# A change to a kernel

A Trainium2 kernel in raw Bass. Each change is traced through the code before it is run; then its result is given, and at the end why.

## The inputs

The reference program's inputs, by name, type and shape:

~~~text
L0_attn_x: float32 [1, 2048, 128]
L0_attn_phazor_init_re: float32 [128]
L0_attn_phazor_init_im: float32 [128]
L0_attn_phazor_angle: float32 [128]
L0_attn_ln_minus_ln_phazor_abs: float32 [128]
L0_attn_last_conv_re: float32 [128]
L0_attn_last_conv_im: float32 [128]
L0_attn_ln_phazor_scale: float32 [128]
L0_ffn_W_r: float32 [128, 128]
L0_ffn_W_k: float32 [128, 128]
L0_ffn_W_v: float32 [128, 128]
L0_ffn_mu_r: float32 [128]
L0_ffn_mu_k: float32 [128]
L1_attn_norm_g: float32 [128]
L1_attn_norm_b: float32 [128]
L1_attn_f_Win: float32 [512, 128]
L1_attn_f_convw: float32 [256, 1, 4]
L1_attn_f_convb: float32 [256]
L1_attn_f_Wx: float32 [40, 256]
L1_attn_f_Wdt: float32 [256, 8]
L1_attn_f_bdt: float32 [256]
L1_attn_f_Alog: float32 [256, 16]
L1_attn_f_D: float32 [256]
L1_attn_f_Wout: float32 [128, 256]
L1_attn_b_Win: float32 [512, 128]
L1_attn_b_convw: float32 [256, 1, 4]
L1_attn_b_convb: float32 [256]
L1_attn_b_Wx: float32 [40, 256]
L1_attn_b_Wdt: float32 [256, 8]
L1_attn_b_bdt: float32 [256]
L1_attn_b_Alog: float32 [256, 16]
L1_attn_b_D: float32 [256]
L1_attn_b_Wout: float32 [128, 256]
L1_ffn_ln1_g: float32 [128]
L1_ffn_ln1_b: float32 [128]
L1_ffn_ln2_g: float32 [128]
L1_ffn_ln2_b: float32 [128]
L1_ffn_wq: float32 [128, 128]
L1_ffn_bq: float32 [128]
L1_ffn_wk: float32 [128, 128]
L1_ffn_bk: float32 [128]
L1_ffn_wv: float32 [128, 128]
L1_ffn_bv: float32 [128]
L1_ffn_wo: float32 [128, 128]
L1_ffn_bo: float32 [128]
L1_ffn_gate_w: float32 [128, 8]
L1_ffn_gate_b: float32 [8]
L1_ffn_w1: float32 [8, 128, 512]
L1_ffn_b1: float32 [8, 512]
L1_ffn_w2: float32 [8, 512, 128]
L1_ffn_b2: float32 [8, 128]
~~~

## The kernel

This version passes the check below. Parts that the changes do not touch are left out, as marked.

~~~python
from contextlib import ExitStack
import numpy as np
import concourse.bass as bass
from concourse import mybir
F32 = mybir.dt.float32
BF16 = mybir.dt.bfloat16
I32 = mybir.dt.int32
ALU = mybir.AluOpType
ACT = mybir.ActivationFunctionType
AX = mybir.AxisListType
P = 128
T = 2048
NT = T // P
CH = 512
NCH = T // CH
TPC = CH // P
# ... lines 17 to 20 left out
NH, HD = 16, 8
NE, NF = 8, 512
NFB = NF // P
DI, NS, KC, DR = 256, 16, 4, 8
# ... lines 25 to 44 left out
def layer0_stage(nc, S, dr):
    with ExitStack() as ctx:
        def sb(name, shape, dt=F32):
            return ctx.enter_context(nc.sbuf_tensor(name, shape, dt))
        def sem(name):
            return S.enter_sem(nc, name)
        X = sb("l0_x", [P, NT, P])
        XN = sb("l0_xn", [P, NT, P])
# ... lines 53 to 74 left out
        W = sb("l0_w", [P, 3, P])
# ... lines 76 to 79 left out
        banks = S.banks
        x_in = [sem(f"l0_x_in{q}") for q in range(4)]
        vec_in, w_in = sem("l0_vec_in"), sem("l0_w_in")
        pool_c, dve_c, act_c = sem("l0_pool_chain"), sem("l0_dve_chain"), sem("l0_act_chain")
# ... lines 84 to 122 left out
        def _(act):
# ... lines 124 to 146 left out
            act.activation(rstd[:, :], lnv[:, :], ACT.Exp, scale=-0.5).then_inc(rstd1_ready, 1)
# ... lines 148 to 150 left out
            act.activation(rstd2[:, :], lnv[:, :], ACT.Exp, scale=-0.5).then_inc(rstd2_ready, 1)
            for c in range(NCH):
                act.wait_ge(xh_psum, 2 * c + 1)
                act.activation(S.xh[:, 0, c * CH:(c + 1) * CH], banks[c][:, :], ACT.Copy).then_inc(act_c, 1)
                act.wait_ge(xh_psum, 2 * c + 2)
                act.activation(S.xh[:, 1, T - (c + 1) * CH:T - c * CH], banks[4 + c][:, :], ACT.Copy).then_inc(act_c, 1)
        @block.vector
        def _(dve):
            count = [0]
            def link(ins):
                count[0] += 1
                ins.then_inc(dve_c, 1)
                dve.wait_ge(dve_c, count[0])
# ... lines 164 to 167 left out
            for q in range(4):
                dve.wait_ge(x_in[q], 16)
                for i in range(4 * q, 4 * q + 4):
                    last = dve.bn_stats(st6[:, i, :], X[:, i, :])
# ... lines 172 to 177 left out
            for i in range(NT):
                dve.tensor_scalar(XN[:, i, :], X[:, i, :], mv[:, i, 0:1], rstd[:, i:i + 1],
                                  ALU.subtract, ALU.mult).then_inc(xn_ready, 1)
# ... lines 181 to 184 left out
            link(dve.tensor_tensor(turns[:, :], turns[:, :], whole[:, :], ALU.subtract))
            link(dve.tensor_scalar(p_re[:, :], turns[:, :], 0.25, None, ALU.add))
            link(dve.tensor_scalar(p_im[:, :], p_re[:, :], ROUND, -ROUND, ALU.add, ALU.add))
            dve.sem_inc(turn_ready, 1)
            link(dve.tensor_tensor(whole[:, :], p_re[:, :], p_im[:, :], ALU.subtract))
            dve.sem_inc(turn_ready, 1)
# ... lines 191 to 201 left out
            dve.tensor_tensor(in_re, tmp1, tmp2, ALU.subtract)
# ... lines 203 to 219 left out
            dve.tensor_tensor_scan(turns[:, :], r_abs.to_broadcast([P, T]), p_re[:, :], in_re, ALU.mult, ALU.add)
            link(dve.tensor_tensor_scan(whole[:, :], r_abs.to_broadcast([P, T]), p_im[:, :], in_im,
# ... lines 222 to 224 left out
            link(dve.tensor_tensor(s_mix[:, :], p_re[:, :], p_im[:, :], ALU.subtract))
            for c in range(NCH):
                sl = slice(c * CH, (c + 1) * CH)
# ... lines 228 to 232 left out
            for c in range(NCH):
                dve.wait_ge(back_done, c + 1)
                link(dve.tensor_tensor(X[:, TPC * c:TPC * (c + 1), :], X[:, TPC * c:TPC * (c + 1), :],
                                       banks[c][:, :].rearrange("p (i d) -> p i d", d=P), ALU.add))
                for i in range(TPC * c, TPC * (c + 1)):
                    last = dve.bn_stats(st6[:, i, :], X[:, i, :])
# ... lines 239 to 244 left out
            for i in range(NT):
                last = dve.tensor_scalar(S.xn1[:, i, :], X[:, i, :], mv[:, i, 0:1], rstd[:, i:i + 1],
                                         ALU.subtract, ALU.mult)
# ... lines 248 to 250 left out
            dve.sem_inc(w2_ready, 1)
            link(dve.tensor_tensor(S.res[:, :, :], X[:, :, :], S.xn1[:, :, :], ALU.add))
# ... lines 253 to 256 left out
        def _(pe):
            pe.wait_ge(ident_ready, 2)
            for i in range(NT):
                pe.wait_ge(xn_ready, i + 1)
                mm = pe.transpose(banks[i // TPC][:, P * (i % TPC):P * (i % TPC + 1)], XN[:, i, :], ident_w[:, :])
                if i % TPC == TPC - 1:
                    mm.then_inc(xT_psum, 1)
# ... lines 264 to 283 left out
            for c in range(NCH):
                pe.wait_ge(mix_ready, c + 1)
                for i in range(TPC * c, TPC * (c + 1)):
                    mm = pe.transpose(banks[c][:, P * (i % TPC):P * (i % TPC + 1)],
                                      s_mix[:, P * i:P * (i + 1)], ident_w[:, :])
                mm.then_inc(back_done, 1)
            pe.wait_ge(w2_ready, 1)
            for c in range(NCH):
                pe.wait_ge(xh_ready, TPC * (c + 1))
                for i in range(TPC):
                    mm = pe.transpose(banks[c][:, P * i:P * (i + 1)], XN[:, TPC * c + i, :], ident_w[:, :])
                mm.then_inc(xh_psum, 1)
                for i in range(TPC):
                    k = TPC - 1 - i
                    mm = pe.matmul(banks[4 + c][:, P * k:P * (k + 1)], XN[:, TPC * c + i, :], S.flip[:, :],
                                   start=True, stop=True)
                mm.then_inc(xh_psum, 1)
NG = 4
HG = NH // NG
DQ = 9 * HD
DM = DQ + 3
VW = 32
def attention_prep_stage(nc, S, dr):
    with ExitStack() as ctx:
        def sb(name, shape, dt=F32):
            return ctx.enter_context(nc.sbuf_tensor(name, shape, dt))
        def sem(name):
            return S.enter_sem(nc, name)
        W = sb("ap_w", [P, 3, P])
# ... lines 313 to 316 left out
        banks = S.banks
        w_in, dve_c = sem("ap_w_in"), sem("ap_dve_chain")
        ones_ready, ones_in = sem("ap_ones_ready"), sem("ap_ones_in")
        hn_ready, qk_psum, v_psum = sem("ap_hn"), sem("ap_qk_psum"), sem("ap_v_psum")
        f_ready, hi_ready, v_ready = sem("ap_f"), sem("ap_hi"), sem("ap_v")
        rem1_ready, parts_ready = sem("ap_rem1"), sem("ap_parts_ready")
        stored = [sem("ap_stored_q"), sem("ap_stored_k")]
        block = ctx.enter_context(nc.Block())
        def V(name):
            return S.vec[:, VCOL[name]:VCOL[name] + 1]
        @block.sync
        def _(sp):
            for i, n in enumerate(("wq", "wk", "wv")):
# ... lines 330 to 343 stand in the diff
        @block.scalar
        def _(act):
            for w, bias in enumerate(("bq", "bk")):
                if w:
                    act.wait_ge(parts_ready, w)
                    act.wait_ge(stored[0], 16)
                for c in range(NCH):
                    act.wait_ge(qk_psum, NCH * w + c + 1)
                    act.activation(rem[:, c * CH:(c + 1) * CH], banks[4 * w + c][:, :], ACT.Identity,
                                   bias=V(bias)).then_inc(f_ready, 1)
                act.wait_ge(f_ready, NCH * (w + 1))
                act.activation(parts[:, 0, :], rem[:, :], ACT.Copy).then_inc(hi_ready, 1)
        @block.vector
        def _(dve):
            count = [0]
            def link(ins):
                count[0] += 1
                ins.then_inc(dve_c, 1)
                dve.wait_ge(dve_c, count[0])
            link(dve.tensor_copy(S.identb[:, :], S.ident[:, :]))
            dve.tensor_scalar(hn[:, :], S.xh[:, 0, :], V("ln1_g"), V("ln1_b"), ALU.mult, ALU.add).then_inc(hn_ready, 1)
            for w in range(2):
                dve.wait_ge(hi_ready, w + 1)
                link(dve.tensor_tensor(rem[:, :], rem[:, :], parts[:, 0, :], ALU.subtract))
                link(dve.tensor_copy(parts[:, 1, :], rem[:, :]))
                dve.tensor_tensor(parts[:, 2, :], rem[:, :], parts[:, 1, :], ALU.subtract).then_inc(parts_ready, 1)
            dve.wait_ge(w_in, 64)
            for c in range(NCH):
                dve.wait_ge(v_psum, c + 1)
                for i in range(TPC):
                    dve.tensor_tensor(S.v[:, :, TPC * c + i, :],
                                      banks[c][:, P * i:P * (i + 1)].rearrange("p (g d) -> p g d", g=NG),
                                      bv[:, :].rearrange("p (g d) -> p g d", g=NG), ALU.add).then_inc(v_ready, 1)
        @block.tensor
        def _(pe):
# ... lines 379 to 383 left out
                              start=True, stop=True).then_inc(qk_psum, 1)
            pe.wait_ge(f_ready, NCH)
            for c in range(NCH):
                for i in range(TPC):
                    t = TPC * c + i
                    mm = pe.matmul(banks[c][:, P * i:P * (i + 1)], hn[:, P * t:P * (t + 1)], W[:, 2, :],
                                   start=True, stop=True)
                mm.then_inc(v_psum, 1)
def attention_stage(nc, S, dr):
    with ExitStack() as ctx:
        def sb(name, shape, dt=F32):
# ... lines 395 to 636 stand in the diff
        def sb(name, shape, dt=F32):
            return ctx.enter_context(nc.sbuf_tensor(name, shape, dt))
        def sem(name):
            return S.enter_sem(nc, name)
        W = sb("ao_w", [P, P])
        bo = sb("ao_bo", [P, P])
        oT = sb("ao_oT", [P, T])
        nat = sb("ao_nat", [P, NT, P])
        w_in, oT_psum, oT_ready, proj_done, dve_c = (sem("ao_w_in"), sem("ao_oT_psum"), sem("ao_oT_ready"),
                                                     sem("ao_proj"), sem("ao_dve_chain"))
        nat_ready = sem("ao_nat_ready")
        banks = S.banks
        block = ctx.enter_context(nc.Block())
# ... lines 650 to 655 left out
        def _(act):
            for c in range(NCH):
                act.wait_ge(oT_psum, c + 1)
                act.activation(oT[:, c * CH:(c + 1) * CH], banks[c][:, :], ACT.Copy).then_inc(oT_ready, 1)
        @block.tensor
        def _(pe):
            for c in range(NCH):
                pe.wait_ge(nat_ready, c + 1)
                for i in range(TPC):
                    mm = pe.transpose(banks[c][:, P * i:P * (i + 1)], nat[:, TPC * c + i, :], S.ident[:, :])
                mm.then_inc(oT_psum, 1)
            pe.wait_ge(w_in, 32)
            for c in range(NCH):
                pe.wait_ge(oT_ready, c + 1)
                for i in range(TPC):
                    t = TPC * c + i
                    mm = pe.matmul(banks[4 + c][:, P * i:P * (i + 1)], oT[:, P * t:P * (t + 1)], W[:, :],
                                   start=True, stop=True)
                mm.then_inc(proj_done, 1)
        @block.vector
        def _(dve):
            for c in range(NCH):
                tiles = slice(TPC * c, TPC * (c + 1))
                dve.tensor_copy(nat[:, tiles, :].rearrange("p i (g d) -> p g i d", g=NG),
                                S.v[:, :, tiles, :]).then_inc(nat_ready, 1)
            dve.wait_ge(w_in, 32)
            for c in range(NCH):
                x2 = S.xn1[:, TPC * c:TPC * (c + 1), :]
                r = S.res[:, TPC * c:TPC * (c + 1), :]
                dve.wait_ge(proj_done, c + 1)
                dve.tensor_tensor(x2, x2, banks[4 + c][:, :].rearrange("p (i d) -> p i d", d=P), ALU.add).then_inc(dve_c, 1)
                dve.wait_ge(dve_c, 3 * c + 1)
                dve.tensor_tensor(x2, x2, bo[:, :].unsqueeze(1).to_broadcast([P, TPC, P]), ALU.add).then_inc(dve_c, 1)
                dve.wait_ge(dve_c, 3 * c + 2)
                dve.tensor_tensor(r, r, x2, ALU.add).then_inc(dve_c, 1)
def attention(nc, S, dr):
    with ExitStack() as ctx:
        S.qk_dram = [nc.dram_tensor(f"{n}_parts", [3, P, T], BF16).ap() for n in "qk"]
# ... lines 694 to 701 stand in the diff
                S.end_stage(nc)
            attention_stage(nc, S, dr)
            S.end_stage(nc)
        attention_out_stage(nc, S, dr)
        S.end_stage(nc)
BC = 2 * NS
BC3 = 3 * BC
def mamba_prep_stage(nc, S, dr, d):
    name = "fb"[d]
    with ExitStack() as ctx:
        def sb(n, shape, dt=F32):
            return ctx.enter_context(nc.sbuf_tensor(f"mp{name}_{n}", shape, dt))
        def sem(n):
            return S.enter_sem(nc, f"mp{name}_{n}")
# ... lines 716 to 724 left out
        banks, lo4, hi4 = S.banks, S.psum[:, 0:T], S.psum[:, T:2 * T]
        w_load = sem("w_load")
        pad_ready, xm_ready, dve_c, act_c, pool_c = sem("pad"), sem("xm_r"), sem("dve_chain"), sem("act_chain"), sem("pool_chain")
        u_psum, u_out, z_psum, z_out = sem("u_psum"), sem("u_out"), sem("z_psum"), sem("z_out")
        conv_ready, u_ready = sem("conv"), sem("u_ready")
        xd_psum, hi_ready, dtr_ready, split_done = sem("xd_psum"), sem("hi"), sem("dtr_r"), sem("split")
        dt_psum, relu_ready, soft_ready, aexp_ready = sem("dt_psum"), sem("relu"), sem("soft"), sem("aexp")
        exp_ready = sem("exp_ready")
        block = ctx.enter_context(nc.Block())
# ... lines 734 to 742 left out
        def _(pool):
            pool.memset(up[:, :, 0:KC - 1], 0.0).then_inc(pad_ready, 1)
            if d == 0:
                pool.memset(S.sel[:, :], 0.0).then_inc(pool_c, 1)
                sel = S.sel[:, :].rearrange("k (j m) -> k j m", m=P)
                for r in range(3):
                    pool.wait_ge(pool_c, r + 1)
                    pool.affine_select(out=sel, in_=sel, compare_op=ALU.not_equal, fill=1.0, base=-BC * r,
                                       pattern=[[-1, BC], [0, P]], channel_multiplier=1).then_inc(pool_c, 1)
        @block.scalar
        def _(act):
            for b in range(NB):
                act.wait_ge(u_psum, b + 1)
                act.activation(up[:, b, KC - 1:KC - 1 + T], (lo4, hi4)[b], ACT.Copy).then_inc(u_out, 1)
# ... lines 757 to 763 left out
            act.activation(dtr[BC3:BC3 + DR, :], S.psum[BC3:BC3 + DR, 0:T], ACT.Copy).then_inc(dtr_ready, 1)
            act.wait_ge(dtr_ready, 1)
            act.activation(S.bc[:, :], S.psum[0:BC3, 0:T], ACT.Copy).then_inc(hi_ready, 1)
            a0 = VCOL[f"{name}_Alog0_0"]
            act.activation(S.aneg[:, :], S.vec[:, a0:a0 + NB * NS], ACT.Exp).then_inc(aexp_ready, 1)
# ... lines 769 to 772 left out
            for b in range(NB):
                sf = soft[:, b, 0:T]
                act.wait_ge(act_c, b + 1)
                act.activation(sf, sf, ACT.Exp, scale=-1.0).then_inc(exp_ready, 1)
# ... lines 777 to 781 left out
        def _(dve):
            count = [0]
            def link(ins):
                count[0] += 1
                ins.then_inc(dve_c, 1)
                dve.wait_ge(dve_c, count[0])
            dve.tensor_scalar(xm[:, :], S.xh[:, d, :], V("norm_g"), V("norm_b"), ALU.mult, ALU.add).then_inc(xm_ready, 1)
            for b in range(NB):
                link(dve.tensor_scalar(S.diag[:, b, :], S.ident[:, :], V(f"{name}_D{b}"), None, ALU.mult))
# ... lines 791 to 804 left out
            link(dve.tensor_tensor(rem[0:BC3, :], S.psum[0:BC3, 0:T], S.bc[:, :], ALU.subtract))
            dve.tensor_copy(S.bc[BC:2 * BC, :], rem[BC:2 * BC, :])
            link(dve.tensor_copy(mid[2 * BC:BC3, :], rem[2 * BC:BC3, :]))
            dve.tensor_tensor(S.bc[2 * BC:BC3, :], rem[2 * BC:BC3, :], mid[2 * BC:BC3, :],
                              ALU.subtract).then_inc(split_done, 1)
# ... lines 810 to 821 left out
        def _(pe):
            pe.wait_ge(w_load, 48)
            pe.wait_ge(xm_ready, 1)
            for which, done, free in ((0, u_psum, None), (1, z_psum, u_out)):
                for b in range(NB):
                    if free is not None:
                        pe.wait_ge(free, b + 1)
                    for c in range(NCH):
                        col = DI * which + P * b
                        mm = pe.matmul(banks[4 * b + c], w_in_sb[:, col:col + P], xm[:, c * CH:(c + 1) * CH],
                                       start=True, stop=True)
                    mm.then_inc(done, 1)
            pe.wait_ge(z_out, 1)
            pe.wait_ge(u_ready, NB)
            for c in range(NCH):
                for b in range(NB):
                    mm = pe.matmul(banks[c][0:BC3 + DR, :], w_x[:, b, :], S.u[:, b, c * CH:(c + 1) * CH],
                                   start=(b == 0), stop=(b == NB - 1))
            mm.then_inc(xd_psum, 1)
            pe.wait_ge(dtr_ready, 1)
            pe.wait_ge(z_out, NB)
            for b in range(NB):
                if b:
                    pe.wait_ge(split_done, 1)
                for c in range(NCH):
                    mm = pe.matmul(banks[(4, 0)[b] + c], w_dt[BC3:BC3 + DR, P * b:P * (b + 1)],
                                   dtr[BC3:BC3 + DR, c * CH:(c + 1) * CH], start=True, stop=True)
                mm.then_inc(dt_psum, 1)
def mamba_scan_stage(nc, S, dr, d):
    name = "fb"[d]
    with ExitStack() as ctx:
        def sb(n, shape, dt=F32):
            return ctx.enter_context(nc.sbuf_tensor(f"ms{name}_{n}", shape, dt))
        def sem(n):
            return S.enter_sem(nc, f"ms{name}_{n}")
# ... lines 857 to 864 left out
        block = ctx.enter_context(nc.Block())
        def cols(k):
            return slice((k // NS) * CH, (k // NS + 1) * CH)
        @block.scalar
        def _(act):
            for k in range(NK):
                n = k % NS
                for b in range(NB):
                    if k >= 1:
                        act.wait_ge(scanned, NB * (k - 1) + b + 1)
                    act.activation(decay[b], S.dt[:, b, cols(k)], ACT.Exp,
                                   scale=S.aneg[:, NS * b + n:NS * b + n + 1]).then_inc(decay_ready, 1)
# ... lines 877 to 879 left out
                act.activation(crow[:, k % 2, :], c_bank[k % 2], ACT.Copy).then_inc(c_copied, 1)
# ... lines 881 to 916 left out
        def _(pe):
# ... lines 918 to 929 left out
            for k in range(NK):
# ... lines 931 to 938 left out
                for b in range(NB):
                    pe.wait_ge(weighted, NB * k + b + 1)
                    mm = pe.matmul(y_bank[b], S.ident[:, :], hc[:, k % 2, b, :], start=False, stop=(n == NS - 1))
                mm.then_inc(summed, 1)
def mamba_out_stage(nc, S, dr, d):
    name = "fb"[d]
    with ExitStack() as ctx:
        def sem(n):
            return S.enter_sem(nc, f"mo{name}_{n}")
        w_out = ctx.enter_context(nc.sbuf_tensor(f"mo{name}_w", [P, NB, P], F32))
        nat = ctx.enter_context(nc.sbuf_tensor(f"mo{name}_nat", [P, NCH, CH], F32))
        w_load, out_psum, nat_ready, turned, added = sem("w_load"), sem("psum"), sem("nat_ready"), sem("turned"), sem("added")
        banks = S.banks
# ... lines 952 to 957 left out
        def _(pe):
            pe.wait_ge(w_load, 16)
            for c in range(NCH):
                for i in range(TPC):
                    t = TPC * c + i
                    for b in range(NB):
                        mm = pe.matmul(banks[c][:, P * i:P * (i + 1)], S.zs[:, b, P * t:P * (t + 1)], w_out[:, b, :],
# ... lines 965 to 988 left out
def mamba(nc, S, dr):
    with ExitStack() as ctx:
        def sb(n, shape, dt=F32):
            return ctx.enter_context(nc.sbuf_tensor(f"m_{n}", shape, dt))
        S.u, S.zs, S.dt, S.dtu = (sb(n, [P, NB, T]) for n in ("u", "zs", "dt", "dtu"))
        S.bc = sb("bc", [BC3, T], BF16)
        S.sel = sb("sel", [BC3, BC * P], BF16)
        S.aneg = sb("aneg", [P, NB * NS])
        S.diag = sb("diag", [P, NB, P])
# ... lines 998 to 1006 left out
def moe_prep_stage(nc, S, dr):
    with ExitStack() as ctx:
        def sb(n, shape, dt=F32):
            return ctx.enter_context(nc.sbuf_tensor(f"xp_{n}", shape, dt))
        def sem(n):
            return S.enter_sem(nc, f"xp_{n}")
# ... lines 1013 to 1019 left out
        banks = S.banks
        w_load, rank_ready, dve_c, act_c = sem("w_load"), sem("rank"), sem("dve_chain"), sem("act_chain")
# ... lines 1022 to 1036 left out
        def _(act):
# ... lines 1038 to 1041 left out
            for c in range(NCH):
                act.wait_ge(xn_psum, c + 1)
                act.activation(S.hn2[:, c * CH:(c + 1) * CH], banks[c], ACT.Identity, bias=V("ln2_b"),
                               scale=V("ln2_g")).then_inc(hn_ready, 1)
# ... lines 1046 to 1109 left out
def moe_stage(nc, S, dr):
    with ExitStack() as ctx:
        def sb(n, shape, dt=F32):
            return ctx.enter_context(nc.sbuf_tensor(f"xe_{n}", shape, dt))
        def sem(n):
            return S.enter_sem(nc, f"xe_{n}")
        w1, w2, b1 = sb("w1", [P, 2, NF]), sb("w2", [P, 2, NFB, P]), sb("b1", [P, 2, NFB])
        mid = sb("mid", [P, 2, NFB, CH])
        banks = S.banks
# ... lines 1119 to 1124 left out
            def load(e, par):
                sp.dma_start(w1[:, par, :], dr["w1"][bass.ds(e, 1)].rearrange("o h f -> h (o f)")).then_inc(w_load[par], 16)
                sp.dma_start(w2[:, par, :, :], dr["w2"][bass.ds(e, 1)].rearrange("o (b p) h -> p (o b) h", p=P))\
                    .then_inc(w_load[par], 16)
                sp.dma_start(b1[:, par, :], dr["b1"][bass.ds(e, 1)].rearrange("o p b -> p (o b)")).then_inc(w_load[par], 16)
# ... lines 1130 to 1190 left out
def moe(nc, S, dr):
    with ExitStack() as ctx:
        S.hn2 = ctx.enter_context(nc.sbuf_tensor("x_hn2", [P, T], F32))
        S.oh = ctx.enter_context(nc.sbuf_tensor("x_oh", [P, NT, NE], F32))
# ... lines 1195 to 1198 left out
def build(nc, dr, out, upto=9):
    with ExitStack() as ctx:
        S = Shared()
        S.sems = []
        S.ident = ctx.enter_context(nc.sbuf_tensor("ident", [P, P], F32))
        S.flip = ctx.enter_context(nc.sbuf_tensor("flip", [P, P], F32))
        S.vec = ctx.enter_context(nc.sbuf_tensor("vec", [P, NV], F32))
        S.res = ctx.enter_context(nc.sbuf_tensor("res", [P, NT, P], F32))
        S.xn1 = ctx.enter_context(nc.sbuf_tensor("xn1", [P, NT, P], F32))
        S.xh = ctx.enter_context(nc.sbuf_tensor("xh", [P, 2, T], F32))
        psum = ctx.enter_context(nc.psum_tensor("psum", [P, 8 * CH], F32))
        S.psum = psum
        S.banks = [psum[:, i * CH:(i + 1) * CH] for i in range(8)]
        S.sc01, S.sc23 = psum[:, 0:2 * CH], psum[:, 2 * CH:4 * CH]
# ... lines 1213 to 1270 left out
~~~

## The check

Each version is built for the chip and then run in the instruction-level simulator with its race detector on. The run must end, and the outputs must be finite and agree with the reference within bounds. A version can fail by a data race, a semaphore race, a deadlock, NaN or inf, wrong values, a read of memory that it has not written, or a refusal by the build. The simulator fills memory that was never written with NaN and refuses most reads of bytes that still belong to an earlier tile. The race detector takes semaphore waits and drains, with what follows from them, as order. Queue order serves between TensorE's matmuls and transposes, except in the row-tile case below; on another engine it does not order a compute instruction's write after an earlier compute instruction's read, whatever the distance. It also counts as data races, when nothing orders them, two engines on one PSUM bank and 32-partition quadrant, reads included; two matmuls from different row tiles of one tiling mode into one bank and quadrant; and two Pool instructions in which different Q7 cores both read or both write the same 16 partitions, the cores being counted from each operand's start partition. A wait on an engine's compute instruction covers its earlier compute instructions. Most reads of SBUF or PSUM bytes last written under another tensor's name are refused, padding included.

## Change 1, to the kernel above

~~~diff
--- before.py
+++ after.py
@@ -330,14 +330,14 @@
                 sp.dma_start(W[:, i, :], dr[n]).then_inc(w_in, 16)
             sp.dma_start(bv[:, :], dr["bv"]).then_inc(w_in, 16)
             sp.wait_ge(ones_ready, 1)
-            for g in range(NG):
-                sp.dma_start(S.ks[DQ:DM, HG * g * T:HG * (g + 1) * T].rearrange("r (h t) -> r h t", t=T),
+            for buf in range(2):
+                sp.dma_start(S.ks[DQ:DM, buf, :].rearrange("r (h t) -> r h t", t=T),
                              S.ones[0:3, :].unsqueeze(1).to_broadcast([3, HG, T])).then_inc(ones_in, 16)
             for w in range(2):
                 sp.wait_ge(parts_ready, w + 1)
                 sp.dma_start(S.qk_dram[w].rearrange("i f t -> f i t"), parts[:, :, :]).then_inc(stored[w], 16)
                 sp.wait_ge(stored[w], 16)
-            sp.wait_ge(ones_in, 16 * NG)
+            sp.wait_ge(ones_in, 16 * 2)
         @block.gpsimd
         def _(pool):
             pool.memset(S.ones[:, :], 1.0).then_inc(ones_ready, 1)
@@ -395,242 +395,279 @@
             return ctx.enter_context(nc.sbuf_tensor(name, shape, dt))
         def sem(name):
             return S.enter_sem(nc, name)
-        vg = sb("at_vg", [P, NT, HG, VW])
+        NSTEP = NG * NCH
+        NU = NSTEP * NT
+        JOBS = 2 * TPC * NCH
+        LEAD = 10
+        ROWS = HG * TPC
+        HALF = 8 * HD
+        vg = sb("at_vg", [P, 2, NT, HG, VW])
         probs = sb("at_probs", [P, 2, 2, 2 * CH])
         osb = sb("at_osb", [P, CH])
-        ROWS = HG * TPC
-        NMAX = ROWS * NCH
-        PER = NMAX // NT
-        LEAD = 8 * PER
-        TURN = (NMAX - LEAD) // PER
-        mpart = sb("at_mpart", [P, ROWS, NCH])
-        mx = sb("at_mx", [P, HG, TPC])
+        mpart = sb("at_mpart", [P, 2, HG, TPC, NCH])
+        mneg = sb("at_mneg", [P, HG, TPC])
         mrem = sb("at_mrem", [P, HG, TPC])
         m3 = sb("at_m3", [P, HG, 3, TPC], BF16)
         mrow = sb("at_mrow", [3 * ROWS, P], BF16)
         rden = sb("at_rden", [P, TPC, HG])
         s_banks = [[S.banks[0], S.banks[1]], [S.banks[2], S.banks[3]]]
         s_pair = S.sc01, S.sc23
-        o_bank, t_bank, m_bank = S.banks[4], S.banks[5], [S.banks[6], S.banks[7]]
-        t_bf = t_bank.bitcast(BF16)
-        q_in = [sem(f"at_q_in{g}") for g in range(NG)]
-        k_in = [sem(f"at_k_in{g}") for g in range(NG)]
+        o_bank, ring = S.banks[4], S.banks[5:8]
+        loaded = [sem(f"at_loaded{g}") for g in range(NG)]
         mrow_in = sem("at_mrow_in")
-        dve_c, pool_c, sp_c, pe_c = (sem(f"at_{n}_chain") for n in ("dve", "pool", "sp", "pe"))
-        max_scores, max_free = sem("at_max_scores"), sem("at_max_free")
-        m3_ready, mT_psum, mrow_ready = sem("at_m3"), sem("at_mT"), sem("at_mrow_ready")
-        scores = sem("at_scores")
-        probs_ready, probs_free = sem("at_probs_ready"), sem("at_probs_free")
-        vg_ready = sem("at_vg_ready")
-        o_copied, o_turned, o_normed = sem("at_o_copied"), sem("at_o_turned"), sem("at_o_normed")
+        ring_full, ring_free = sem("at_ring_full"), sem("at_ring_free")
+        neg_ready, split, m3_ready, mrow_ready = sem("at_neg"), sem("at_split"), sem("at_m3"), sem("at_mrow_ready")
+        scores, probs_ready, weighed = sem("at_scores"), sem("at_probs_ready"), sem("at_weighed")
+        vg_clear, vg_ready = sem("at_vg_clear"), sem("at_vg_ready")
+        o_copied, rden_ready, o_normed = sem("at_o_copied"), sem("at_rden_ready"), sem("at_o_normed")
         block = ctx.enter_context(nc.Block())
-        HT = HG * T
-        NSTEP = NG * NCH
-        assert NCH == 4
-        def group_of(s):
-            return (s >> 2) & 3
-        def chunk_of(s):
-            return s & 3
+        LOADS = 3 * (2 * HG + HG)
+        MT_AT, OT_AT = 13, 3
+        def head(g, j):
+            return slice(j * T, (j + 1) * T)
+        class Ring:
+            def __init__(self):
+                self.used = 0
+            def take(self):
+                self.used += 1
+                return self.used - 1
+        def pair_job(n):
+            s, m = divmod(n, JOBS)
+            jp, rest = divmod(m, TPC * NCH)
+            i, kc = divmod(rest, NCH)
+            return s, jp, i, kc
+        def jobs_beside(u, half):
+            n = JOBS + LEAD + 2 * u + half
+            return [n] if n < NSTEP * JOBS else []
+        turned_at, uses = {}, 2 * (JOBS + LEAD) + 1
+        for u in range(NU):
+            s, kt = divmod(u, NT)
+            uses += 2 * len(jobs_beside(u, 0))
+            if s and kt == OT_AT:
+                uses += 1
+                turned_at[s - 1] = uses
+            uses += s + 1 < NSTEP and kt == MT_AT
+            uses += 2 * len(jobs_beside(u, 1))
         @block.sync
         def _(sp):
-            def load(g):
-                for h in range(HG * g, HG * (g + 1)):
+            def load(g, j):
+                h, buf = HG * g + j, g % 2
+                for i in range(3):
+                    rows = slice(3 * HD * i, 3 * HD * (i + 1))
+                    sp.dma_start(S.qs[rows, buf, head(g, j)],
+                                 S.qk_dram[0][i:i + 1, HD * h:HD * (h + 1), :].to_broadcast([3, HD, T]))\
+                        .then_inc(loaded[g], 16)
+                    sp.dma_start(S.ks[rows, buf, head(g, j)],
+                                 S.qk_dram[1][:, HD * h:HD * (h + 1), :]).then_inc(loaded[g], 16)
+                if j % 2:
                     for i in range(3):
-                        rows = slice(3 * HD * i, 3 * HD * (i + 1))
-                        sp.dma_start(S.qs[rows, h * T:(h + 1) * T],
-                                     S.qk_dram[0][i:i + 1, HD * h:HD * (h + 1), :].to_broadcast([3, HD, T]))\
-                            .then_inc(q_in[g], 16)
-                        sp.dma_start(S.ks[rows, h * T:(h + 1) * T],
-                                     S.qk_dram[1][:, HD * h:HD * (h + 1), :]).then_inc(k_in[g], 16)
+                        n = 3 if i < 2 else 2
+                        rows = slice(64 + 3 * HD * i, 64 + 3 * HD * i + n * HD)
+                        sp.dma_start(S.qm[rows, buf, head(g, j // 2)],
+                                     S.qk_dram[0][i:i + 1, HD * h:HD * (h + 1), :].to_broadcast([n, HD, T]))\
+                            .then_inc(loaded[g], 16)
+                        sp.dma_start(S.km[rows, buf, head(g, j // 2)],
+                                     S.qk_dram[1][0:n, HD * h:HD * (h + 1), :]).then_inc(loaded[g], 16)
             def place_max(s):
                 sp.wait_ge(mrow_ready, s + 1)
-                sp.sem_inc(sp_c, 1)
+                g, c = divmod(s, NCH)
                 for j in range(HG):
-                    sp.dma_start(S.qs[DQ:DM, bass.ds(group_of(s) * HT + chunk_of(s) * CH + j * T, CH)]
+                    sp.dma_start(S.qs[DQ:DM, g % 2, j * T + c * CH:j * T + (c + 1) * CH]
                                  .rearrange("r (i p) -> r i p", p=P),
                                  mrow[3 * TPC * j:3 * TPC * (j + 1), :]).then_inc(mrow_in, 16)
-            load(0)
+            for j in range(HG):
+                load(0, j)
             place_max(0)
-            for g in range(1, NG):
-                load(g)
-            with sp.Fori(1, NSTEP) as s:
+            for j in range(HG):
+                load(1, j)
+            for s in range(1, NSTEP):
                 place_max(s)
+                g, c = divmod(s, NCH)
+                if 1 <= g < NG - 1 and c < 2:
+                    sp.wait_ge(scores, 2 * NT * NCH * g)
+                    load(g + 1, 2 * c)
+                    load(g + 1, 2 * c + 1)
             sp.wait_ge(mrow_in, 16 * HG * NSTEP)
         @block.gpsimd
         def _(pool):
-            pool.memset(vg[:, :, :, :], 0.0).then_inc(pool_c, 1)
-            pool.wait_ge(pool_c, 1)
-            pool.memset(vg[:, :, :, HD:HD + 1], 1.0).then_inc(pool_c, 1)
-            pool.wait_ge(pool_c, 2)
-            with pool.Fori(0, NG) as g:
-                pool.wait_ge(probs_free, g * (NCH * NT) + 2)
-                pool.sem_inc(pool_c, 1)
-                pool.tensor_copy(vg[:, :, :, 0:HD],
-                                 S.v[:, bass.ds(g, 1), :, :].rearrange("p o i (j d) -> p (o i) j d", d=HD))\
-                    .then_inc(vg_ready, 1)
+            pool.memset(vg[:, :, :, :, :], 0.0).then_inc(vg_clear, 1)
+            pool.wait_ge(vg_clear, 1)
+            pool.memset(vg[:, :, :, :, HD:HD + 1], 1.0).then_inc(vg_clear, 1)
+            pool.wait_ge(vg_clear, 2)
+            def values(g):
+                if g >= 2:
+                    pool.wait_ge(weighed, NCH * NT * (g - 1))
+                pool.tensor_copy(vg[:, g % 2, :, :, 0:HD],
+                                 S.v[:, g, :, :].rearrange("p i (j d) -> p i j d", d=HD)).then_inc(vg_ready, 1)
+            def split_max(s):
+                pool.wait_ge(neg_ready, s + 1)
+                if s:
+                    pool.wait_ge(mrow_ready, s)
+                pool.tensor_copy(m3[:, :, 0, :], mneg[:, :, :]).then_inc(split, 1)
+                pool.wait_ge(split, 3 * s + 1)
+                pool.tensor_tensor(mrem[:, :, :], mneg[:, :, :], m3[:, :, 0, :], ALU.subtract).then_inc(split, 1)
+                pool.wait_ge(split, 3 * s + 2)
+                pool.tensor_copy(m3[:, :, 1, :], mrem[:, :, :]).then_inc(split, 1)
+                pool.wait_ge(split, 3 * s + 3)
+                pool.tensor_tensor(m3[:, :, 2, :], mrem[:, :, :], m3[:, :, 1, :], ALU.subtract).then_inc(m3_ready, 1)
+            values(0)
+            values(1)
+            for s in range(NSTEP):
+                split_max(s)
+                g, c = divmod(s, NCH)
+                if c == 1 and 1 <= g < NG - 1:
+                    values(g + 1)
         @block.scalar
         def _(act):
-            with act.Fori(0, NSTEP) as s:
-                for kt in range(NT):
-                    act.wait_ge(probs_free, s * NT + (kt + 1))
-                    for p in range(2):
-                        act.wait_ge(scores, s * (2 * NT) + (2 * kt + p + 1))
-                        act.activation(probs[:, kt % 2, p, :], s_pair[p], ACT.Exp,
-                                       scale=float(HD) ** -0.5).then_inc(probs_ready, 1)
+            for u in range(NU):
+                s, kt = divmod(u, NT)
+                if u >= 2:
+                    act.wait_ge(weighed, u - 1)
+                for p in range(2):
+                    act.wait_ge(scores, 2 * u + p + 1)
+                    act.activation(probs[:, u % 2, p, :], s_pair[p], ACT.Exp, scale=float(HD) ** -0.5).then_inc(probs_ready, 1)
+                if s and kt == 0:
+                    act.wait_ge(weighed, u)
+                    if s >= 2:
+                        act.wait_ge(ring_full, turned_at[s - 2])
+                    act.activation(osb[:, :], o_bank, ACT.Copy).then_inc(o_copied, 1)
+            act.wait_ge(weighed, NU)
+            act.wait_ge(ring_full, turned_at[NSTEP - 2])
+            act.activation(osb[:, :], o_bank, ACT.Copy).then_inc(o_copied, 1)
         @block.vector
         def _(dve):
-            def maxima(s, lo, hi):
-                for m in range(lo, min(hi, NMAX)):
-                    row, kc = divmod(m, NCH)
-                    dve.wait_ge(max_scores, s * NMAX + (m + 1))
-                    dve.reduce_max(mpart[:, row, kc:kc + 1], m_bank[m % 2], AX.X).then_inc(max_free, 1)
-            def split_max(s):
-                dve.wait_ge(max_free, s * NMAX + (NMAX + 2))
-                dve.tensor_reduce(mx[:, :, :].rearrange("p j i -> p (j i)"), mpart[:, :, :], AX.X, ALU.max).then_inc(dve_c, 1)
-                dve.wait_ge(dve_c, s * 6 + 1)
-                dve.tensor_scalar(mrem[:, :, :], mx[:, :, :], -1.0, None, ALU.mult).then_inc(dve_c, 1)
-                dve.wait_ge(dve_c, s * 6 + 2)
-                dve.tensor_copy(m3[:, :, 0, :], mrem[:, :, :]).then_inc(dve_c, 1)
-                dve.wait_ge(dve_c, s * 6 + 3)
-                dve.tensor_tensor(mrem[:, :, :], mrem[:, :, :], m3[:, :, 0, :], ALU.subtract).then_inc(dve_c, 1)
-                dve.wait_ge(dve_c, s * 6 + 4)
-                dve.tensor_copy(m3[:, :, 1, :], mrem[:, :, :]).then_inc(dve_c, 1)
-                dve.wait_ge(dve_c, s * 6 + 5)
-                dve.tensor_tensor(m3[:, :, 2, :], mrem[:, :, :], m3[:, :, 1, :], ALU.subtract).then_inc(dve_c, 1)
-                dve.wait_ge(dve_c, s * 6 + 6)
-                dve.sem_inc(m3_ready, 1)
-            def place_rows(s, first=False):
-                if not first:
-                    dve.wait_ge(mrow_in, s * (16 * HG))
-                dve.wait_ge(mT_psum, s + 1)
-                dve.tensor_copy(mrow[:, :], t_bf[0:3 * ROWS, 0:P]).then_inc(mrow_ready, 1)
-            def take_out(s):
-                dve.wait_ge(probs_free, s * NT + (NT + 2))
-                dve.tensor_copy(osb[:, :], o_bank).then_inc(o_copied, 1)
+            r = Ring()
+            def maxima(n):
+                s, jp, i, kc = pair_job(n)
+                for b in range(2):
+                    x = r.take()
+                    dve.wait_ge(ring_full, x + 1)
+                    if s >= 2 and i == 0 and kc == 0:
+                        dve.wait_ge(neg_ready, s - 1)
+                    dve.reduce_max(mpart[:, s % 2, 2 * jp + b, i, kc:kc + 1], ring[x % 3], AX.X).then_inc(ring_free, 1)
+                if n % JOBS == JOBS - 1:
+                    dve.wait_ge(ring_free, r.used)
+                    if s:
+                        dve.wait_ge(m3_ready, s)
+                    dve.tensor_reduce(mneg[:, :, :].rearrange("p j i -> p (j i)"),
+                                      mpart[:, s % 2, :, :, :].rearrange("p j i c -> p (j i) c"),
+                                      AX.X, ALU.max, negate=True).then_inc(neg_ready, 1)
+            def place_rows(s):
+                x = r.take()
+                dve.wait_ge(ring_full, x + 1)
+                if s:
+                    dve.wait_ge(mrow_in, 16 * HG * s)
+                dve.tensor_copy(mrow[:, :], ring[x % 3].bitcast(BF16)[0:3 * ROWS, 0:P]).then_inc(mrow_ready, 1)
+                dve.sem_inc(ring_free, 1)
             def norm_out(s):
-                dve.wait_ge(o_turned, s + 1)
-                turned = t_bank.rearrange("p (i j c) -> p i j c", i=TPC, c=VW)
-                dve.reciprocal(rden[:, :, :], turned[:, :, :, HD]).then_inc(o_normed, 1)
-                dve.wait_ge(o_normed, s * 2 + 3)
-                width = TPC * HG * HD
-                dve.tensor_tensor(S.v.rearrange("p g i c -> p (g i c)")[:, bass.ds(s * width, width)]
-                                  .rearrange("p (i j d) -> p i j d", i=TPC, d=HD),
+                x = r.take()
+                g, c = divmod(s, NCH)
+                dve.wait_ge(ring_full, x + 1)
+                turned = ring[x % 3].rearrange("p (i j c) -> p i j c", i=TPC, c=VW)
+                if s:
+                    dve.wait_ge(o_normed, s)
+                dve.reciprocal(rden[:, :, :], turned[:, :, :, HD]).then_inc(rden_ready, 1)
+                dve.wait_ge(rden_ready, s + 1)
+                dve.tensor_tensor(S.v[:, g, TPC * c:TPC * (c + 1), :].rearrange("p i (j d) -> p i j d", d=HD),
                                   turned[:, :, :, 0:HD], rden[:, :, :].unsqueeze(3).to_broadcast([P, TPC, HG, HD]),
                                   ALU.mult).then_inc(o_normed, 1)
-                dve.wait_ge(o_normed, s * 2 + 4)
-            def step(s, first=False, ahead=2):
-                for kt in range(NT):
-                    if not first and kt == 1:
-                        take_out(s - 1)
-                    if ahead >= 1 and kt == TURN:
-                        split_max(s + 1)
-                    if ahead >= 1 and kt == TURN + 2:
-                        place_rows(s + 1)
-                    if ahead >= 1 and kt < TURN:
-                        maxima(s + 1, LEAD + PER * kt, LEAD + PER * (kt + 1))
-                    if ahead >= 2 and kt >= TURN:
-                        maxima(s + 2, PER * (kt - TURN), PER * (kt - TURN + 1))
-                    if not first and kt == 3:
-                        norm_out(s - 1)
-            dve.sem_inc(max_free, 2)
-            dve.sem_inc(o_copied, 1)
-            dve.sem_inc(o_normed, 2)
-            maxima(0, 0, NMAX)
-            split_max(0)
-            maxima(1, 0, PER)
-            place_rows(0, first=True)
-            maxima(1, PER, LEAD)
-            step(0, first=True)
-            with dve.Fori(1, NSTEP - 2) as s:
-                step(s)
-            step(NSTEP - 2, ahead=1)
-            step(NSTEP - 1, ahead=0)
-            take_out(NSTEP - 1)
+                dve.wait_ge(o_normed, s + 1)
+                dve.sem_inc(ring_free, 1)
+            for n in range(JOBS):
+                maxima(n)
+            place_rows(0)
+            for n in range(JOBS, JOBS + LEAD):
+                maxima(n)
+            for u in range(NU):
+                s, kt = divmod(u, NT)
+                for n in jobs_beside(u, 0):
+                    maxima(n)
+                if s and kt == OT_AT:
+                    norm_out(s - 1)
+                if s + 1 < NSTEP and kt == MT_AT:
+                    place_rows(s + 1)
+                for n in jobs_beside(u, 1):
+                    maxima(n)
             norm_out(NSTEP - 1)
         @block.tensor
         def _(pe):
-            def maxima(s, lo, hi):
-                heads, queries = group_of(s) * HT, group_of(s) * HT + chunk_of(s) * CH
-                for m in range(lo, min(hi, NMAX)):
-                    row, kc = divmod(m, NCH)
-                    j, i = divmod(row, TPC)
-                    pe.wait_ge(max_free, s * NMAX + (m + 1))
-                    pe.matmul(m_bank[m % 2], S.qs[0:DQ, bass.ds(queries + (j * T + i * P), P)],
-                              S.ks[0:DQ, bass.ds(heads + (j * T + kc * CH), CH)], start=True, stop=True)\
-                        .then_inc(max_scores, 1)
-            def turn_max(n):
-                pe.wait_ge(m3_ready, n)
-                pe.sem_inc(pe_c, 1)
-                pe.transpose(t_bf[0:3 * ROWS, 0:P], m3[:, :, :, :].rearrange("p j r i -> p (j r i)"),
-                             S.identb[:, :]).then_inc(mT_psum, 1)
-            def score(s, kt, p, b):
-                heads, queries = group_of(s) * HT, group_of(s) * HT + chunk_of(s) * CH
-                if b == 0:
-                    pe.wait_ge(probs_ready, s * (2 * NT) + (2 * kt + p + 1))
-                j = 2 * p + b
-                mm = pe.matmul(s_banks[p][b], S.ks[0:DM, bass.ds(heads + (j * T + kt * P), P)],
-                               S.qs[0:DM, bass.ds(queries + j * T, CH)], start=True, stop=True)
-                if b:
-                    mm.then_inc(scores, 1)
-            def weigh(s, kt):
+            r = Ring()
+            def maxima(n):
+                s, jp, i, kc = pair_job(n)
+                g, c = divmod(s, NCH)
+                buf = g % 2
+                x, y = r.take(), r.take()
+                if y >= 3:
+                    pe.wait_ge(ring_free, y - 2)
+                q = slice(2 * jp * T + c * CH + i * P, 2 * jp * T + c * CH + (i + 1) * P)
+                k = slice(2 * jp * T + kc * CH, 2 * jp * T + (kc + 1) * CH)
+                pe.matmul(ring[x % 3], S.qs[0:HALF, buf, q], S.ks[0:HALF, buf, k], start=True, stop=True)\
+                    .then_inc(ring_full, 1)
+                q = slice(jp * T + c * CH + i * P, jp * T + c * CH + (i + 1) * P)
+                k = slice(jp * T + kc * CH, jp * T + (kc + 1) * CH)
+                pe.matmul(ring[y % 3], S.qm[64:64 + HALF, buf, q], S.km[64:64 + HALF, buf, k], start=True, stop=True)\
+                    .then_inc(ring_full, 1)
+            def turn_max(s):
+                x = r.take()
+                pe.wait_ge(m3_ready, s + 1)
+                pe.wait_ge(ring_free, x - 2)
+                pe.transpose(ring[x % 3].bitcast(BF16)[0:3 * ROWS, 0:P], m3[:, :, :, :].rearrange("p j r i -> p (j r i)"),
+                             S.identb[:, :]).then_inc(ring_full, 1)
+            def turn_out(s):
+                x = r.take()
+                pe.wait_ge(o_copied, s + 1)
+                pe.wait_ge(ring_free, x - 2)
+                for i in range(TPC):
+                    mm = pe.transpose(ring[x % 3][:, P * i:P * (i + 1)], osb[:, P * i:P * (i + 1)], S.ident[:, :])
+                mm.then_inc(ring_full, 1)
+            def score(u, p):
+                s, kt = divmod(u, NT)
+                g, c = divmod(s, NCH)
+                if u:
+                    pe.wait_ge(probs_ready, 2 * u + p - 1)
+                for b in range(2):
+                    j = 2 * p + b
+                    mm = pe.matmul(s_banks[p][b], S.ks[0:DM, g % 2, j * T + kt * P:j * T + (kt + 1) * P],
+                                   S.qs[0:DM, g % 2, j * T + c * CH:j * T + (c + 1) * CH], start=True, stop=True)
+                mm.then_inc(scores, 1)
+            def weigh(u):
+                s, kt = divmod(u, NT)
+                g = s // NCH
                 if kt == 0:
-                    pe.wait_ge(o_copied, s + 1)
-                pe.wait_ge(probs_ready, s * (2 * NT) + (2 * kt + 4))
+                    if s:
+                        pe.wait_ge(o_copied, s)
+                    pe.wait_ge(vg_ready, g + 1)
+                pe.wait_ge(probs_ready, 2 * u + 2)
                 for j in range(HG):
-                    mm = pe.matmul(o_bank[VW * j:VW * (j + 1), :], vg[:, kt, j, :],
-                                   probs[:, kt % 2, j // 2, CH * (j % 2):CH * (j % 2 + 1)],
+                    mm = pe.matmul(o_bank[VW * j:VW * (j + 1), :], vg[:, g % 2, kt, j, :],
+                                   probs[:, u % 2, j // 2, CH * (j % 2):CH * (j % 2 + 1)],
                                    start=(kt == 0), stop=(kt == NT - 1), tile_position=(0, VW * j))
-                mm.then_inc(probs_free, 1)
-            def turn_out(s):
-                pe.wait_ge(mrow_ready, s + 1)
-                pe.wait_ge(o_copied, s + 2)
-                for i in range(TPC):
-                    mm = pe.transpose(t_bank[:, P * i:P * (i + 1)], osb[:, P * i:P * (i + 1)], S.ident[:, :])
-                mm.then_inc(o_turned, 1)
-            def step(s, first=False, ahead=2):
-                pe.wait_ge(mrow_in, s * (16 * HG) + 16 * HG)
-                def beside(kt, lo, hi):
-                    if ahead >= 1 and kt < TURN:
-                        maxima(s + 1, LEAD + PER * kt + lo, LEAD + PER * kt + hi)
-                    if ahead >= 2 and kt >= TURN:
-                        maxima(s + 2, PER * (kt - TURN) + lo, PER * (kt - TURN) + hi)
-                for kt in range(NT):
-                    score(s, kt, 0, 0)
-                    score(s, kt, 0, 1)
-                    beside(kt, 0, 1)
-                    score(s, kt, 1, 0)
-                    score(s, kt, 1, 1)
-                    beside(kt, 1, 2)
-                    if kt:
-                        if kt == 1:
-                            pe.wait_ge(vg_ready, group_of(s) + 1)
-                        weigh(s, kt - 1)
-                    elif not first:
-                        weigh(s - 1, NT - 1)
-                    beside(kt, 2, 3)
-                    beside(kt, 3, 4)
-                    if not first and kt == 2:
-                        turn_out(s - 1)
-                    if ahead >= 1 and kt == TURN + 1:
-                        pe.wait_ge(o_normed, s * 2 + 2)
-                        turn_max(s + 2)
-            pe.sem_inc(probs_free, 2)
-            pe.sem_inc(probs_ready, 2)
-            pe.wait_ge(q_in[0], 16 * 3 * HG)
-            pe.wait_ge(k_in[0], 16 * 3 * HG)
-            maxima(0, 0, NMAX)
-            maxima(1, 0, PER)
-            turn_max(1)
-            maxima(1, PER, LEAD)
-            step(0, first=True)
-            for n in range(1, NG):
-                pe.wait_ge(q_in[n], 16 * 3 * HG)
-                pe.wait_ge(k_in[n], 16 * 3 * HG)
-            with pe.Fori(1, NSTEP - 2) as s:
-                step(s)
-            step(NSTEP - 2, ahead=1)
-            step(NSTEP - 1, ahead=0)
-            weigh(NSTEP - 1, NT - 1)
+                mm.then_inc(weighed, 1)
+            pe.wait_ge(loaded[0], 16 * LOADS)
+            for n in range(JOBS):
+                maxima(n)
+            turn_max(0)
+            for n in range(JOBS, JOBS + LEAD):
+                maxima(n)
+            for u in range(NU):
+                s, kt = divmod(u, NT)
+                if kt == 0:
+                    pe.wait_ge(mrow_in, 16 * HG * (s + 1))
+                if kt == 4 and s % NCH == NCH - 2 and s // NCH + 1 < NG:
+                    pe.wait_ge(loaded[s // NCH + 1], 16 * LOADS)
+                score(u, 0)
+                score(u, 1)
+                for n in jobs_beside(u, 0):
+                    maxima(n)
+                if u:
+                    weigh(u - 1)
+                if s and kt == OT_AT:
+                    turn_out(s - 1)
+                if s + 1 < NSTEP and kt == MT_AT:
+                    turn_max(s + 1)
+                for n in jobs_beside(u, 1):
+                    maxima(n)
+            weigh(NU - 1)
             turn_out(NSTEP - 1)
 def attention_out_stage(nc, S, dr):
     with ExitStack() as ctx:
@@ -694,8 +731,10 @@
         S.v = ctx.enter_context(nc.sbuf_tensor("at_v", [P, NG, NT, HG * HD], F32))[:, :, :, :]
         S.identb = ctx.enter_context(nc.sbuf_tensor("identb", [P, P], BF16))
         with ExitStack() as big:
-            S.qs = big.enter_context(nc.sbuf_tensor("at_qs", [P, NH * T], BF16))
-            S.ks = big.enter_context(nc.sbuf_tensor("at_ks", [P, NH * T], BF16))
+            S.qs = big.enter_context(nc.sbuf_tensor("at_qs", [P, 2, HG * T], BF16))
+            S.ks = big.enter_context(nc.sbuf_tensor("at_ks", [P, 2, HG * T], BF16))
+            S.qm = big.enter_context(nc.sbuf_tensor("at_qm", [P, 2, HG // 2 * T], BF16))
+            S.km = big.enter_context(nc.sbuf_tensor("at_km", [P, 2, HG // 2 * T], BF16))
             with ExitStack() as c2:
                 S.ones = c2.enter_context(nc.sbuf_tensor("at_ones", [3, T], BF16))
                 attention_prep_stage(nc, S, dr)
~~~

### Trace

1. Hunks in order.
- Prep: the ones rows of `S.ks[DQ:DM, buf, :]` are filled for two buffers, and the wait becomes `ones_in` 32.
- Attention buffers: `vg` doubles; `mpart` gets a parity dimension; `mneg` is new; banks 5, 6 and 7 form `ring`; semaphores `ring_full`, `ring_free`, `loaded`, `neg_ready`, `split` and `weighed` are new; loops are unrolled.
- SP: `load(g, j)` also fills `qm`/`km`, and later groups reuse buffer `g % 2`.
- Pool: `values` and `split_max`. ACT: also copies `o_bank` to `osb`. DVE: `maxima`, `place_rows`, `norm_out`. PE: 64-row maxima in two row tiles, all ring uses, scores, weighing.
- Allocation: `qs`/`ks` are 32 KiB each, `qm`/`km` 16 KiB each.

2. Space. `qs`+`ks` were 128 KiB; the four tensors now take 96 KiB. `vg` grows by 8 KiB, so the total falls.

3. Loads. Each j issues 6 DMAs, and odd j issues 6 more: 24 + 12 = 36 = `LOADS`, so `16 * LOADS` = 576 is the full sum. `qm` rows run 64–88, 88–112 and 112–128, covering all that `64:64+HALF` reads. The ninth product (low × low) is absent from the maxima only; an approximate maximum cancels in the softmax. Ones rows 72–74 are never overwritten by loads.

4. Does a reload overwrite data in use? At s=4, SP waits `scores` ≥ 128, which is every score of steps 0–3; those steps' maxima stand earlier on PE. Load(2) then fills buffer 0. It completes issue at s=5, and PE waits `loaded[2]` at s=6, kt=4; jobs for step 8 begin at s=6, kt=11. Place_max(5) needs rows placed at step 4, kt=13, which depends on neither load. No cycle forms.

5. Job counts. JOBS=32, NSTEP=16, and jobs beside u are n=42+2u+half. Step s+1's last job is n=32s+63, at kt=10, half 1. `turn_max` is at kt=13. The last job, 511, is at u=234. PE and DVE take uses in the same order: 64, one turn, 20, then half 0, out, max, half 1. `turned_at` starts from 85 and follows that order.

6. Scores, probabilities and output. `score(u,p)` waits 2u+p-1, the reader of that pair one unit back. ACT waits `weighed` u-1 before reusing `probs[u % 2]`. At u=16s it waits `weighed` u, then copies bank 4; `weigh(u)` waits `o_copied` s. Before overwriting `osb`, ACT waits for `turned_at[s-2]`. These close in both directions.

7. Pool. `values(2)` at s=5 waits `weighed` 64, the whole of group 0. `split` reaches 3s+1, 3s+2 and 3s+3 as waited. Writing `m3` waits `mrow_ready` s, after PE has read it. `mneg` is rewritten only after `m3_ready` s. `mpart[s % 2]` is rewritten only after `neg_ready` s-1. `S.v[g]` is written by `norm_out` after weighing that waited `vg_ready` g+1. All ordered.

8. Row tiles. The two matmuls of a job go to ring banks x%3 and (x+1)%3, which differ. A bank comes back after three uses, so its order rests on `ring_free`: `pe.wait_ge(ring_free, y - 2)` must mean uses 0..y-3 are read.

9. Who increments `ring_free`? `reduce_max(...).then_inc(ring_free, 1)` does so at completion. `norm_out` does it by `dve.sem_inc(ring_free, 1)` after `dve.wait_ge(o_normed, s + 1)`, which covers all earlier DVE work. `place_rows` does `tensor_copy(...).then_inc(mrow_ready, 1)` and then `dve.sem_inc(ring_free, 1)` with no wait between. The Trainium skill's PSUM page says a sequencer-only increment waits for earlier instructions to be dispatched, not completed.

10. Is the copy itself exposed? With x the turn's use, bank x%3 is next written by use x+3, in the pair x+3, x+4, whose wait is x+2. That value needs the `reduce_max` of x+1, which follows the copy and covers it. After the turn at s=14 no third use follows. The copy is safe.

11. Is the read before it exposed? Take s=0, kt=13. Uses so far are 85 + 4·13 + 2 = 139, so the turn is x=139. PE waits `ring_free` ≥ 137 for it, leaving the reductions of 137 and 138 possibly unfinished. DVE dispatches both, finds `ring_full` ≥ 140 and `mrow_in` ≥ 64 (place_max(0), long past), dispatches the copy and runs `sem_inc`. Neither wait proves reduction 138 complete.

12. The next PE job takes 140 and 141 and waits `ring_free` ≥ 139. The intended 139 increments are uses 0..138. The value can also be made of uses 0..137 plus the early `sem_inc`. Use 141 writes bank 141%3 = 0 of the ring, and 138%3 = 0 is the bank that reduction 138 reads. No `mrow_ready` or `neg_ready` wait stands in between on PE.

13. Does the first turn already show this? There x=64, and DVE waited `ring_free` ≥ 64 itself before `tensor_reduce`. The following pair's wait of 64 is met before the `sem_inc`, so the pattern first appears at use 139 and recurs each step through s=13.

14. Weighing. Reloads, probabilities, output copy and Pool chain close. The one opening is `ring_free`: its value 139 can be met by the reduction's increment or by the unordered `sem_inc`, with a bank conflict behind it. The wait is met before the conflicting matmul, so a semaphore race is expected first and a data race second. The reservation is whether the detector lets a wait on `sem_inc` cover earlier DVE instructions; if it does, the version passes.

Verdict before the run: it fails with a semaphore race (chance of passing: 45 in 100).

### Result

The version failed with a semaphore race.

~~~text
SemaphoreRace: PE (I-5066) waits for semaphore $106 at_ring_free >= 139, which can be met by DVE (I-2659) (incremented it to 138), DVE (I-2661) (incremented it to 139) and also by DVE (I-2659) (incremented it to 138), DVE (I-2665) (incremented it to 140): on hardware the wait may pass after either.
~~~

## Trying a fix

Steps 9 to 12 found this: I-2659 and I-2661 are the reductions of uses 137 and 138, I-2665 is the `sem_inc` in `place_rows`, and I-5066 is PE's wait for 139. The increment needs a wait on its copy, as `norm_out` has.

~~~diff
--- before.py
+++ after.py
@@ -559,4 +559,5 @@
                     dve.wait_ge(mrow_in, 16 * HG * s)
                 dve.tensor_copy(mrow[:, :], ring[x % 3].bitcast(BF16)[0:3 * ROWS, 0:P]).then_inc(mrow_ready, 1)
+                dve.wait_ge(mrow_ready, s + 1)
                 dve.sem_inc(ring_free, 1)
             def norm_out(s):
~~~

Copy s raises `mrow_ready` to s + 1, and no other printed line raises it. Waiting for it covers the copy and every earlier reduction, so `sem_inc` can only follow the increment to 139. DVE waits on its own issued copy, which adds no cycle; counts and space stay the same. The `norm_out` increment is already ordered. The remaining risk is a later fault that this first one hid. Chance of passing: 88 in 100.

The patched version passed the check.

The run confirms that the wait on `mrow_ready` ends the semaphore race and that no second fault stood behind it in the check; the patched version was not run on a chip. The patch cures the fault and keeps the whole change. It gives up one overlap: DVE now holds its later work until each copy in `place_rows` is complete. No other printed `ring_free` increment needs mending.

## Why change 1 failed

The rule is in the Trainium skill's PSUM page: a sequencer instruction waits for earlier work to be dispatched, not completed, so its increment may overtake those of earlier reads. Before the change, bank 5 was freed after each turned maximum through `mrow_ready`, raised by the copy itself, and after each turned output but the last two through `o_normed`; the maxima had banks 6 and 7 and `max_free`, which the reductions raised themselves after its opening `sem_inc`.

A chip could be harmed (not run): use 141 writes ring bank 0 while the reduction of 138 may still read it, a `PSUM_COLLISION`.

The trace in hindsight. Steps 9, 11 and 12 decided it. Step 13's exemption of the first turn holds, since DVE itself waits `ring_free` 64 first, and step 10's safe copy holds too. The result answers step 14's reservation: the bare `sem_inc` was not taken as ordered after the earlier reduction, so it could stand in for that reduction's increment. The second fault it named, the bank conflict, was not reported. The patched version lacks it, because reaching 139 now needs the reduction of use 138.

To carry over. When one counting semaphore frees slots of a shared ring, check for each wait that every increment it does not count is ordered after the wait or after the increments it counts. Where one engine makes all the reads, as here, it is enough that each increment sits on the reading instruction or follows a wait on it; a bare `sem_inc` can stand in for an earlier reader's increment when nothing orders it after that increment.
